# A change to a kernel

A Trainium2 kernel in raw Bass for eight cores. Each change is traced through the code before it is run; then its result is given, and at the end why.

## The inputs

From the reference program:

~~~python
kernel_name = 'mk_recurrent_d1_jaxref_1024_3e0c96'
def setup_inputs(seed: int = 0):
    np.random.seed(seed)
    _w = jnp.asarray
    def _L0_attn_setup():
        import jax, jax.numpy as jnp
        import numpy as np
        B, S, D, H, DOUT = (4, 2048, 1024, 4, 1024)
        key = jax.random.key(seed)
        ks = jax.random.split(key, 11)
        x = jax.random.normal(ks[0], (B, S, D), dtype=jnp.float32)
        phase = jax.random.normal(ks[1], (H, D), dtype=jnp.float32) * 0.02
        sc = 1.0 / np.sqrt(D)
        Wq = jax.random.normal(ks[2], (D, H * D), dtype=jnp.float32) * sc
        bq = jnp.zeros((H * D,), dtype=jnp.float32)
        Wk = jax.random.normal(ks[3], (D, H * D), dtype=jnp.float32) * sc
        bk = jnp.zeros((H * D,), dtype=jnp.float32)
        Wv = jax.random.normal(ks[4], (D, H * D), dtype=jnp.float32) * sc
        bv = jnp.zeros((H * D,), dtype=jnp.float32)
        Wo = jax.random.normal(ks[5], (H * D, DOUT), dtype=jnp.float32) / np.sqrt(H * D)
        bo = jnp.zeros((DOUT,), dtype=jnp.float32)
        return {'x': x, 'phase': phase, 'Wq': Wq, 'bq': bq, 'Wk': Wk, 'bk': bk, 'Wv': Wv, 'bv': bv, 'Wo': Wo, 'bo': bo}
    _L0_attn_in = _L0_attn_setup()
    def _L0_ffn_setup():
        import jax, jax.numpy as jnp
        import numpy as np
        B, T, D = (2, 2048, 1024)
        E, DFF, TOPK = (8, 4096, 2)
        TEMPERATURE = 1.0
        key = jax.random.key(seed)
        k_x, k_w1, k_w2, k_r = jax.random.split(key, 4)
        x = jax.random.normal(k_x, (B, T, D), dtype=jnp.float32)
        W1 = jax.random.normal(k_w1, (E, DFF, D), dtype=jnp.float32) * 0.02
        W2 = jax.random.normal(k_w2, (E, D, DFF), dtype=jnp.float32) * 0.02
        Wr = jax.random.normal(k_r, (E, D), dtype=jnp.float32) * 0.02
        return {'x': x, 'W1': W1, 'W2': W2, 'Wr': Wr}
    _L0_ffn_in = _L0_ffn_setup()
    _d = {
        "L0_attn_x": _L0_attn_in["x"],
        "L0_attn_phase": _L0_attn_in["phase"],
        "L0_attn_Wq": _L0_attn_in["Wq"],
        "L0_attn_bq": _L0_attn_in["bq"],
        "L0_attn_Wk": _L0_attn_in["Wk"],
        "L0_attn_bk": _L0_attn_in["bk"],
        "L0_attn_Wv": _L0_attn_in["Wv"],
        "L0_attn_bv": _L0_attn_in["bv"],
        "L0_attn_Wo": _L0_attn_in["Wo"],
        "L0_attn_bo": _L0_attn_in["bo"],
        "L0_ffn_W1": _L0_ffn_in["W1"],
        "L0_ffn_W2": _L0_ffn_in["W2"],
        "L0_ffn_Wr": _L0_ffn_in["Wr"],
    }
    _x0 = _d["L0_attn_x"]
    _d["L0_attn_x"] = jax.random.normal(jax.random.fold_in(jax.random.key(seed), 1), (2, 8192, 1024), dtype=_x0.dtype)
    del _x0
    return _d
~~~

## The kernel

This version passes the check below. Parts that the changes do not touch are left out, as marked.

~~~python
import contextlib
import numpy as np
import ml_dtypes
import concourse.bass as bass
import concourse.mybir as mybir
from concourse.bass_utils import run_bass_kernel_spmd
F32, BF16 = mybir.dt.float32, mybir.dt.bfloat16
I32 = mybir.dt.int32
AF = mybir.ActivationFunctionType
ALU = mybir.AluOpType
AX = mybir.AxisListType
D = 1024
H = 4
NG = 4
E = 8
NT = 39
NSTEP = 2 * NT
NPAIR = NT
NSLOT = NT * 128
NONE = 16384
RING = 45056
PI2 = 1.5707963267948966
SBUF0 = 16512
def build_program():
    nc = bass.Bass("TRN2", target_bir_lowering=False)
    xf = nc.dram_tensor("xf", [2048, D], F32, kind="ExternalInput").ap()
    xr = nc.dram_tensor("xr", [2048, D], F32, kind="ExternalInput").ap()
    wqk_p = nc.dram_tensor("wqk_p", [8, 128, 8192], F32, kind="ExternalInput").ap()
    wv_p = nc.dram_tensor("wv_p", [8, 128, 4096], F32, kind="ExternalInput").ap()
    wo_p = nc.dram_tensor("wo_p", [2, 8, 128, 2048], F32, kind="ExternalInput").ap()
    wg = nc.dram_tensor("wg", [8192, 8192], F32, kind="ExternalInput").ap()
    wrt_h = nc.dram_tensor("wrt_h", [128, 64], F32, kind="ExternalInput").ap()
    phct_h = nc.dram_tensor("phct_h", [128, 32], F32, kind="ExternalInput").ap()
    bqk_h = nc.dram_tensor("bqk_h", [128, 64], F32, kind="ExternalInput").ap()
    bv_h = nc.dram_tensor("bv_h", [8, 512], F32, kind="ExternalInput").ap()
    bo_h = nc.dram_tensor("bo_h", [1, D], F32, kind="ExternalInput").ap()
    eyeb_h = nc.dram_tensor("eyeb_h", [128, 128], BF16, kind="ExternalInput").ap()
    eyef_h = nc.dram_tensor("eyef_h", [128, 128], F32, kind="ExternalInput").ap()
    tri_h = nc.dram_tensor("tri_h", [128, 256], BF16, kind="ExternalInput").ap()
    rc_h = nc.dram_tensor("rc_h", [128, 184], F32, kind="ExternalInput").ap()
    x_slots = nc.dram_tensor("x_slots", [NSLOT, D], BF16, kind="Internal").ap()
    y_scr = [nc.dram_tensor(f"y_scr{i}", [NSLOT, 512], F32, kind="Internal").ap() for i in range(2)]
    out_d = nc.dram_tensor("out", [2048, D], F32, kind="ExternalOutput").ap()
    ctx = contextlib.ExitStack()
    with ctx:
        psa = lambda name: ctx.enter_context(nc.psum_tensor(name, [128, 512], F32))
        sem = lambda name: ctx.enter_context(nc.semaphore(name=name))
        size = {F32: 4, BF16: 2, I32: 4}
        def at(off, name, cols, dt):
            return nc.alloc_sbuf_tensor_at(name, [128, cols], dt, offset=SBUF0 + off)[:], \
                off + cols * size[dt]
# ... lines 52 to 78 left out
        RA, RB, RC, RD = R, R + 90112, R + 122880, R + 155648
# ... lines 80 to 88 left out
        PR = o
# ... lines 90 to 145 left out
        ew, emask, k128 = rc[:, 0:8], rc[:, 8:72], rc[:, 72:88]
        sio, fk, c8 = rc[:, 88:88 + NSTEP], rc[:, 168:172], rc[:, 176:184]
        o = RD + 12288
        tidx, o = at(o, "tidx", 8 * NPAIR, I32)
# ... lines 150 to 156 left out
        ne, o = at(o, "ne", 16, F32)
        le, o = at(o, "le", NSTEP * 16, F32)
        le2, o = at(o, "le2", 256, F32)
        lne2, o = at(o, "lne2", 256, F32)
# ... lines 161 to 191 left out
        for i in range(2):
            t_, o = at(o, f"hT{i}", 2048, BF16)
            hT.append(t_)
        ys = []
        for i in range(3):
            t_, o = at(o, f"ys{i}", 512, F32)
            ys.append(t_)
        assert o <= RB
        o = RD
# ... lines 201 to 205 left out
        oo = o
        yl = []
        for i in range(2):
            t_, o = at(o, f"yl{i}", 1024, F32)
            yl.append(t_)
        assert o <= RD + 12288
        sco = []
# ... lines 213 to 216 left out
        for i in range(8):
            t_, o = at((RA if i < 4 else RB) + (i % 4) * 8192, f"wv_s{i}", 4096, BF16)
            wv_s.append(t_)
        outT, o = at(RC, "outT", 16384, BF16)
# ... lines 221 to 261 left out
        po = bank[6:8]
        m_sp = sem("misc_sp_landed")
        m_rc = sem("router_consts_landed")
        m_pool = sem("misc_pool_landed")
        m_bo = sem("bo_landed")
        s_cst = sem("consts_set")
        s_trig = sem("sin_cos")
        s_wcl = sem("wcl_steps")
        s_selw = sem("selw_steps")
        s_x = [sem(f"x_landed{i}") for i in range(8)]
        s_ln = sem("ln_steps")
        s_lnv = sem("ln_log_var")
        s_rstd = sem("ln_rstd")
        s_xn = sem("xn_ready")
        s_xtp = sem("xn_transposed")
        s_xte = sem("xT_evicted")
        s_w0 = [sem(f"wqk_first_landed{i}") for i in range(4)]
        s_pan = [sem("wqk_landed0"), sem("wqk_landed1")]
        s_blk = sem("qk_block")
        s_blke = sem("qk_evicted")
        s_prod = sem("prod_ready")
        s_sel = sem("score_sums")
        s_zi = sem("slots_zeroed")
        s_fx = [sem("fx_landed0"), sem("fx_landed1")]
        s_lg = sem("logits_mm")
        s_rt = sem("router_steps")
        s_ged = sem("gate_exp")
        s_pre = sem("ranks_mm")
        s_slot = sem("slots_ready")
        s_tab = sem("run_tables_ready")
        s_disp = sem("rows_dispatched")
        s_xl = [sem(f"slot_rows_landed{i}") for i in range(2)]
        s_wp = [sem(f"weight_piece_landed{i}") for i in range(4)]
        s_hm = sem("h_mm")
        s_sil = sem("h_evicted")
        s_htp = sem("h_transposed")
        s_hte = sem("hT_evicted")
        s_p2 = sem("piece2_used")
        s_ym = sem("y_mm")
        s_ye = sem("y_evicted")
        s_yst = [sem(f"y_stored{i}") for i in range(3)]
        s_yl = [sem("y_reloaded0"), sem("y_reloaded1")]
        s_sco = sem("scores_scaled")
        s_sct = sem("scores_transposed")
        s_atn = sem("scores_copied")
        s_sm = sem("softmax_steps")
        s_exp = sem("softmax_exp")
        s_dg = sem("mixing_diagonals")
        s_wv = [sem(f"wv_landed{i}") for i in range(8)]
        s_bv = [sem(f"bv_landed{i}") for i in range(3)]
        s_v = sem("v_mm")
        s_ve = sem("v_evicted")
        s_o = sem("mixed_mm")
        s_oe = sem("outT_evicted")
        s_wo = [sem(f"wo_landed{i}") for i in range(5)]
        s_wod = sem("wo_slot_done")
        s_wob = sem("wo_bank_done")
        s_yg = [sem("y_gathered0"), sem("y_gathered1")]
        s_yc = sem("y_combine_steps")
        s_gt = sem("gate_silu")
        s_zx = [sem(f"zx_landed{i}") for i in range(4)]
        s_se = sem("s_gated")
        s_fo = sem("out_ready")
        s_od = [sem(f"out_stored{i}") for i in range(4)]
        MISC_SP = 3 * 16
        NU = 32
        NW = 128
        def out_rows(i):
            g, nhf, h = i // 8, (i // 4) % 2, i % 4
            r = h * 512 + g * 128
            return slice(r, r + 128), slice(nhf * 512, (nhf + 1) * 512)
        def combine_at(i):
            return 8 + 3 * i if i < 8 else 4 * i + 1
        half_tile_at = {combine_at(i): i for i in range(8 * NG)}
        def tile_of(i):
            return (i % 4) * 4 + i // 8
        with nc.Block() as block:
            @block.sync
            def _(e):
                def load_slots(i):
                    t = i % NT
                    if i >= 2:
                        e.wait_ge(s_xtp, 32 + i - 1)
                    e.dma_start(out=xl[i % 2],
                                in_=x_slots[t * 128:(t + 1) * 128, :]).then_inc(s_xl[i % 2], 16)
                def reload_y(i):
                    t = i % NT
                    e.wait_ge(s_ye, 2 * (i - 1))
                    for nh in range(2):
                        j = 2 * t + nh
                        e.wait_ge(s_yst[j % 3], 16 * (j // 3 + 1))
                        e.dma_start(out=yl[i % 2][:, nh * 512:(nh + 1) * 512],
                                    in_=y_scr[nh][t * 128:(t + 1) * 128, :]).then_inc(s_yl[i % 2], 16)
                def store_y(i):
                    t = i % NT
                    for nh in range(2):
                        j = 2 * i + nh
                        e.wait_ge(s_ye, j + 1)
                        e.dma_start(out=y_scr[nh][t * 128:(t + 1) * 128, :],
                                    in_=ys[j % 3]).then_inc(s_yst[j % 3], 16)
                def load_x(i):
                    if i >= 4:
                        e.wait_ge(s_od[i % 4], 16 * (i // 4))
                    rows, cols = out_rows(i)
                    e.dma_start(out=zx[i % 4], in_=xr[rows, cols]).then_inc(s_zx[i % 4], 16)
                def store_out(i):
                    rows, cols = out_rows(i)
                    e.wait_ge(s_fo, i + 1)
                    e.dma_start(out=out_d[rows, cols], in_=zx[i % 4]).then_inc(s_od[i % 4], 16)
                def finish_group(g):
                    for i in range(g * 8, g * 8 + 4):
                        store_out(i)
                    for i in range(g * 8 + 4, g * 8 + 8):
                        load_x(i)
                    for i in range(g * 8 + 4, g * 8 + 8):
                        store_out(i)
                    if g < NG - 1:
                        for i in range(g * 8 + 8, g * 8 + 12):
                            load_x(i)
                e.dma_start(out=x_st[0], in_=xf[0:128, :]).then_inc(s_x[0], 16)
                e.dma_start(out=phcc, in_=phct_h[:, :]).then_inc(m_sp, 16)
                e.dma_start(out=bqk, in_=bqk_h[:, :]).then_inc(m_sp, 16)
                e.dma_start(out=eyeb, in_=eyeb_h[:, :]).then_inc(m_sp, 16)
                for n in range(1, 8):
                    e.dma_start(out=x_st[n], in_=xf[n * 128:(n + 1) * 128, :]).then_inc(s_x[n], 16)
                e.dma_start(out=eyef, in_=eyef_h[:, :]).then_inc(m_rc, 16)
                e.dma_start(out=tri, in_=tri_h[:, :]).then_inc(m_rc, 16)
                e.dma_start(out=rc, in_=rc_h[:, :]).then_inc(m_rc, 16)
                for n in range(8, 16):
                    e.wait_ge(s_xn, n - 7)
                    e.dma_start(out=x_st[n % 8],
                                in_=xf[n * 128:(n + 1) * 128, :]).then_inc(s_x[n % 8], 16)
                for r in range(16):
                    if r >= 2:
                        e.wait_ge(s_xn, 16 + r - 1)
                    e.dma_start(out=fx[r % 2],
                                in_=xr[r * 128:(r + 1) * 128, :]).then_inc(s_fx[r % 2], 16)
                    if r == 4:
                        e.wait_ge(s_cst, 3)
                        for a in range(3):
                            e.dma_start(
                                out=x_slots[a * 1664:(a + 1) * 1664, :]
                                .rearrange("(n p) c -> p n c", p=128),
                                in_=zero.unsqueeze(1).broadcast_to([128, 13, 1024])
                            ).then_inc(s_zi, 16)
                e.wait_ge(s_disp, 512)
                load_slots(0)
                load_slots(1)
                load_slots(2)
                load_slots(3)
                for i in range(NSTEP):
                    if i + 4 < NSTEP:
                        load_slots(i + 4)
                    store_y(i)
                    if NT <= i + 2 < NSTEP:
                        reload_y(i + 2)
                e.wait_ge(s_ym, NSTEP)
                for g in range(NG):
                    for dc in range(8):
                        k = g * 8 + dc
                        if k >= 3:
                            e.wait_ge(s_ve, 4 * (k - 2))
                        e.dma_start(out=bvp[k % 3],
                                    in_=bv_h[dc:dc + 1, :].broadcast_to([128, 512])
                                    ).then_inc(s_bv[k % 3], 16)
                        if k == 2:
                            for i in range(4):
                                load_x(i)
                        if g > 0 and dc == 1:
                            finish_group(g - 1)
                finish_group(NG - 1)
                for i in range(4):
                    e.wait_ge(s_od[i], 16 * 8)
            @block.gpsimd
            def _(e):
                last_row = e.to_reg(8191)
                def ask_ahead(w):
                    for k in range(4):
                        if w == 0:
                            e.wait_ge(s_wp[k], 16)
                        elif k < 2:
                            e.wait_ge(s_hm, 8 * (w - 1) + 4 * k + 4)
                        elif k == 2:
                            e.wait_ge(s_p2, w)
                        else:
                            e.wait_ge(s_ym, 2 * w)
                        for place in range(2):
                            c = w * 8 + k * 2 + place
                            b = RING * (1 - place)
                            e.indirect_dma_start(
                                out=wp[k][:, b:b + 8192], out_offset=None, in_=wg[:, :],
                                in_offset=bass.IndirectOffsetOnAxis(ap=tidx[:, c:c + 1], axis=0),
                                bounds_check=last_row, oob_is_err=False).then_inc(s_wp[k], 16)
                def first_weights(k):
                    e.indirect_dma_start(
                        out=wp[k][:, RING:RING + 8192], out_offset=None, in_=wg[:, :],
                        in_offset=bass.IndirectOffsetOnAxis(ap=idx0[:, k:k + 1], axis=0)
                    ).then_inc(s_wp[k], 16)
                def gather_y(i):
                    t = tile_of(i)
                    if i >= 2:
                        e.wait_ge(s_gt, i - 1)
                    for dst, sl in ((ya, slot1), (yb, slot2)):
                        e.indirect_dma_start(
                            out=dst[i % 2], out_offset=None, in_=y_scr[(i // 4) % 2][:, :],
                            in_offset=bass.IndirectOffsetOnAxis(ap=sl[:, t:t + 1], axis=0)
                        ).then_inc(s_yg[i % 2], 16)
                def wo_panel(q):
                    r = q - 5
                    if r >= 0 and r % 8 < 7:
                        e.wait_ge(s_wod, 7 * (r // 8) + r % 8 + 1)
                    elif r >= 0:
                        e.wait_ge(s_wob, 4 * (r // 8 + 1))
                    e.dma_start(out=wo_s[q % 5],
                                in_=wo_p[(q // 8) % 2, q % 8]).then_inc(s_wo[q % 5], 16)
                for i in range(4):
                    e.dma_start(out=wqk0[:, i * 2048:(i + 1) * 2048],
                                in_=wqk_p[0, :, i * 2048:(i + 1) * 2048]).then_inc(s_w0[i], 16)
                e.dma_start(out=wrt_s, in_=wrt_h[:, :]).then_inc(m_pool, 16)
                e.wait_ge(s_xn, 6)
                e.dma_start(out=wqk1, in_=wqk_p[1]).then_inc(s_pan[1], 16)
                for p in range(2, 8):
                    e.wait_ge(s_blk, 32 * (p - 1))
                    e.dma_start(out=wqk[p % 2], in_=wqk_p[p]).then_inc(s_pan[p % 2], 16)
                e.wait_ge(s_zi, 48)
                e.wait_ge(s_slot, 2)
                for t in range(16):
                    if t % 4 == 0 and t > 0:
                        e.wait_ge(s_blk, 8 * (24 + t // 4))
                    for sl in (slot1, slot2):
                        e.indirect_dma_start(
                            out=x_slots[:, :],
                            out_offset=bass.IndirectOffsetOnAxis(ap=sl[:, t:t + 1], axis=0),
                            in_=fn[t], in_offset=None).then_inc(s_disp, 16)
                e.wait_ge(s_tab, 3)
                first_weights(2)
                first_weights(3)
                e.wait_ge(s_disp, 512)
                first_weights(0)
                first_weights(1)
                e.wait_ge(s_sel, NU)
                for w in range(NPAIR):
                    ask_ahead(w)
                e.wait_ge(s_hm, 8 * NPAIR)
                for p in range(3):
                    e.dma_start(out=wv_s[p], in_=wv_p[p]).then_inc(s_wv[p], 16)
                e.wait_ge(s_ym, NSTEP)
                e.dma_start(out=bo_r[0:1, :], in_=bo_h[:, :]).then_inc(m_bo, 16)
                for i in range(3):
                    e.wait_ge(s_yst[i], 16 * (2 * NSTEP // 3))
                gather_y(0)
                gather_y(1)
                e.dma_start(out=wv_s[3], in_=wv_p[3]).then_inc(s_wv[3], 16)
                for p in range(4, 8):
                    e.dma_start(out=wv_s[p], in_=wv_p[p]).then_inc(s_wv[p], 16)
                    gather_y(p - 2)
                for q in range(5):
                    wo_panel(q)
                gather_y(6)
                gather_y(7)
                for q in range(5, 16):
                    wo_panel(q)
                for g in range(1, NG):
                    gather_y(g * 8)
                    gather_y(g * 8 + 1)
                    for q in range(g * 16, g * 16 + 5):
                        wo_panel(q)
                    for i in range(g * 8 + 2, g * 8 + 8):
                        gather_y(i)
                    for q in range(g * 16 + 5, g * 16 + 16):
                        wo_panel(q)
            @block.tensor
            def _(e):
                def transpose8(n, xn):
                    if n > 0:
                        e.wait_ge(s_xte, n)
                    for c in range(8):
                        i = e.transpose(xtp[:, c * 128:(c + 1) * 128],
                                        xn[:, c * 128:(c + 1) * 128], eyeb)
                    i.then_inc(s_xtp, 1)
                def slot_transposes(i):
                    e.wait_ge(s_xl[i % 2], 16 * (i // 2 + 1))
                    if i >= 2:
                        e.wait_ge(s_hte, 8 * (i // 2))
                    transpose8(32 + i, xl[i % 2])
                def logits(r):
                    if r == 0:
                        e.wait_ge(m_pool, 16)
                    e.wait_ge(s_xte, 16 + r + 1)
                    for dc in range(8):
                        i = e.matmul(rb[:, r * 8:(r + 1) * 8],
                                     xTr[r % 2][:, dc * 128:(dc + 1) * 128],
                                     wrt_s[:, dc * 8:(dc + 1) * 8],
                                     start=(dc == 0), stop=(dc == 7))
                    i.then_inc(s_lg, 1)
                def ranks():
                    e.wait_ge(s_rt, 13)
                    e.matmul(rb[:, 128:264], tri[:, 0:128], a17[:, 0:136], start=True, stop=False)
                    for s in range(1, 17):
                        i = e.matmul(rb[:, 128 + s * 8:264], tri[:, 128:256], a17[:, 0:(17 - s) * 8],
                                     start=False, stop=(s == 16))
                    i.then_inc(s_pre, 1)
                def score_sums(u):
                    pan, g = u // 4, u % 4
                    e.wait_ge(s_prod, 4 * (u + 1))
                    for gg in range(4):
                        for h in range(4):
                            c = ((pan * 4 + h) * 4 + gg) * 32
                            i = e.matmul(sc[g][32 * h:32 * h + 32, :], selw[:, c:c + 32],
                                         prod[(u * 4 + h) % 8][:, gg * 512:(gg + 1) * 512],
                                         start=(pan == 0 and gg == 0),
                                         stop=(pan == 7 and gg == 3))
                    i.then_inc(s_sel, 1)
                cols = [b * 512 for b in range(16)]
                def take_place(i):
                    r = e.alloc_register(f"place{i}")
                    e.reg_load(r, roff[0:1, i:i + 1])
                    v = e.snap(r, donate=True, min_val=0, max_val=RING)
                    return r, [v + b if b else v for b in cols]
                def leave_place(r, at):
                    for a in at:
                        e.free_register(e.lower_val(a * 2))
                    e.free_register(r)
                def weights(k, v):
                    return wp[k][:, bass.ds(v, 512)]
                def free_address(k, at, n):
                    v = at[n]
                    if k == 0 and n:
                        e.free_register(e.lower_val(v))
                    e.free_register(e.lower_val(v * 2 + (SBUF0 + RA + k * 16384)))
# ... lines 592 to 607 left out
                def hidden_transposes(t, q):
                    hq = 8 * t + q
                    e.wait_ge(s_sil, hq + 1)
                    if hq >= 2:
                        e.wait_ge(s_hte, hq - 1)
                    for f in range(4):
                        m = e.transpose(htp[q % 2][:, f * 128:(f + 1) * 128],
                                        hs[q % 2][:, f * 128:(f + 1) * 128], eyeb)
                    m.then_inc(s_htp, 1)
                def outputs(t, q, ats):
# ... lines 618 to 620 left out
                    if c == 0 and i >= 2:
                        e.wait_ge(s_ye, 2 * (i - 1))
                    if q % 4 == 0:
                        e.wait_ge(s_wp[2 + q // 4], 16 * (1 + 2 * (t + 1)))
                    for f in range(4):
                        for nh in range(2):
                            n = (c % 2) * 8 + f * 2 + nh
                            m = e.matmul(yk[2 * x + nh][:],
                                         hT[x][:, c * 512 + f * 128:c * 512 + (f + 1) * 128],
                                         weights(2 + c // 2, ats[x][n]),
# ... lines 631 to 636 left out
                def score_transposes():
                    for g in range(NG):
                        e.wait_ge(s_sco, g + 1)
                        for t in range(4):
                            i = e.transpose(sc[g][:, t * 128:(t + 1) * 128],
                                            sco[g][:, t * 128:(t + 1) * 128], eyef)
                        i.then_inc(s_sct, 1)
                    e.wait_ge(s_atn, 4)
                def expert_pair(t, places):
# ... lines 646 to 664 left out
                    leave_place(r0, at0)
                    following = [take_place(2 * t + 2)] if t + 1 < NPAIR else []
                    outputs(t, 7, ats)
                    leave_place(r1, at1)
# ... lines 669 to 671 left out
                def value(w):
# ... lines 673 to 676 left out
                    if w < 2:
                        e.wait_ge(s_sil, 8 * NPAIR)
                    else:
                        e.wait_ge(s_ve, w - 1)
                    for din in range(8):
# ... lines 682 to 686 left out
                def mix(w):
                    n, j = (w // 32) * 4 + w % 4, w % 4
                    e.wait_ge(s_ve, w + 1)
                    e.wait_ge(s_dg, n + 1)
                    if w >= 2:
                        e.wait_ge(s_oe, w - 1)
                    for gg in range(4):
                        i = e.matmul(po[w % 2][:], v_sb[w % 4][:, gg * 128:(gg + 1) * 128],
                                     dg[:, j * 2048 + gg * 512:j * 2048 + (gg + 1) * 512],
                                     start=(gg == 0), stop=(gg == 3))
                    i.then_inc(s_o, 1)
                def project_out(g):
                    for nhf in range(2):
                        for h in range(4):
                            k = (g * 2 + nhf) * 4 + h
                            if k == 0:
                                e.wait_ge(m_bo, 16)
                                e.wait_ge(s_ye, 2 * NSTEP)
                            if k >= 4:
                                e.wait_ge(s_se, k - 3)
                            e.matmul(sc[h][:], ones[0:1, :], bo_r[0:1, nhf * 512:(nhf + 1) * 512],
                                     start=True, stop=False)
                        for dc in range(8):
                            q = g * 16 + nhf * 8 + dc
                            e.wait_ge(s_wo[q % 5], 16 * (q // 5 + 1))
                            if nhf == 0:
                                e.wait_ge(s_oe, g * 32 + dc * 4 + 4)
                            order = [(j, h) for j in range(4) for h in range(4)] if dc < 7 else \
                                [(j, h) for h in range(4) for j in range(4)]
                            for j, h in order:
# ... lines 717 to 720 left out
                                if dc == 7 and j == 3 and h < 3:
                                    i.then_inc(s_wob, 1)
                            i.then_inc(s_wob if dc == 7 else s_wod, 1)
                e.wait_ge(m_sp, MISC_SP)
                for n in range(4):
                    e.wait_ge(s_xn, n + 1)
                    transpose8(n, xn_b[n % 4])
                for u in range(NU):
                    pan, g = u // 4, u % 4
                    for b in range(8):
                        k = u * 8 + b
                        if pan == 0 and g == 0 and b % 2 == 0:
                            e.wait_ge(s_w0[b // 2], 16)
                        elif pan > 0 and g == 0 and b == 0:
                            e.wait_ge(s_pan[pan % 2], 16 * ((pan + 1) // 2 if pan % 2 else pan // 2))
                        if pan == 0 and b == 0:
                            e.wait_ge(s_xte, 4 * (g + 1))
# ... lines 738 to 779 left out
                def evict_xT(n):
                    e.wait_ge(s_xtp, n + 1)
                    e.copy(xT.rearrange("p (c t) -> p c t", t=2048)[:, :, n * 128:(n + 1) * 128],
                           xtp.rearrange("p (c t) -> p c t", c=8)).then_inc(s_xte, 1)
                def evict_xTr(r):
                    e.wait_ge(s_xtp, 16 + r + 1)
                    if r >= 2:
                        e.wait_ge(s_lg, r - 1)
                    e.copy(xTr[r % 2], xtp).then_inc(s_xte, 1)
                def evict_xTs(i):
                    e.wait_ge(s_xtp, 32 + i + 1)
                    e.copy(xTs[i % 4], xtp).then_inc(s_xte, 1)
                def inverse_std(n):
                    e.wait_ge(s_ln, 2 * n + 2)
                    e.activation(lnv[:, n % 4:n % 4 + 1], mv[:, 2 * (n % 4) + 1:2 * (n % 4) + 2],
                                 AF.Ln, bias=epsc[:, 0:1]).then_inc(s_lnv, 1)
                    e.wait_ge(s_lnv, n + 1)
                    e.activation(rstd[:, n % 4:n % 4 + 1], lnv[:, n % 4:n % 4 + 1],
                                 AF.Exp, scale=-0.5).then_inc(s_rstd, 1)
# ... lines 799 to 859 left out
            def _(e):
                def stats(n, xs, xsem, xval):
                    b = bst[:, 16 * (n % 2):16 * (n % 2) + 12]
                    e.wait_ge(xsem, xval)
                    e.bn_stats(b[:, 0:6], xs[:, 0:512])
                    e.bn_stats(b[:, 6:12], xs[:, 512:1024]).then_inc(s_ln, 1)
                    e.wait_ge(s_ln, 2 * n + 1)
                    e.bn_aggr(mv[:, 2 * (n % 4):2 * (n % 4) + 2], b).then_inc(s_ln, 1)
                def norm(n, xs, xn):
                    e.wait_ge(s_rstd, n + 1)
                    if 4 <= n < 16:
                        e.wait_ge(s_xtp, n - 3)
                    e.tensor_scalar(xn, xs, mv[:, 2 * (n % 4):2 * (n % 4) + 1],
                                    rstd[:, n % 4:n % 4 + 1], ALU.subtract,
                                    ALU.mult).then_inc(s_xn, 1)
                def stats_f(n):
                    stats(n, x_st[n % 8], s_x[n % 8], 16 * (n // 8 + 1))
                def norm_f(n):
                    norm(n, x_st[n % 8], xn_b[n % 4])
                def products(u):
                    for h in range(4):
                        e.wait_ge(s_blke, u * 8 + 4 + h + 1)
                        if h == 0 and u >= 2:
                            e.wait_ge(s_sel, u - 1)
                        e.tensor_mul(
                            prod[(u * 4 + h) % 8].rearrange("p (g t) -> p g t", g=4),
                            qk[u % 2][:, (4 + h) * 512:(5 + h) * 512].unsqueeze(1)
                            .broadcast_to([128, 4, 512]),
                            qk[u % 2][:, 0:2048].rearrange("p (g t) -> p g t", g=4)
                        ).then_inc(s_prod, 1)
# ... lines 890 to 892 left out
                def top_two():
# ... lines 894 to 906 left out
                    e.wait_ge(s_rt, 6)
                    e.scalar_tensor_tensor(lg2, oh1, -3.0e38, lg, ALU.mult, ALU.add).then_inc(s_rt, 1)
                    e.wait_ge(s_rt, 7)
                    e.reduce_max(m2, te(lg2), AX.X).then_inc(s_rt, 1)
# ... lines 911 to 921 left out
                def place_rows():
# ... lines 923 to 945 left out
                    e.scalar_tensor_tensor(te(ps2), over_t(bex), 128.0, te(pos[:, 0:128]),
                                           ALU.mult, ALU.add).then_inc(s_rt, 1)
                    e.wait_ge(s_rt, 24)
                    e.tensor_mul(oh1, oh1, ps2).then_inc(s_rt, 1)
# ... lines 950 to 959 left out
                def runs():
                    e.tensor_copy(ev[:, 0:7], bin_[:, 0:7])
                    e.memset(ev[:, 7:8], float(NT))
                    e.tensor_scalar_add(ev[:, 8:15], bin_[:, 0:7], float(NT))
                    e.memset(ev[:, 15:16], float(NSTEP)).then_inc(s_rt, 1)
                    e.memset(sv[:, 0:1], 0.0)
                    e.wait_ge(s_rt, 29)
                    e.tensor_copy(sv[:, 1:16], ev[:, 0:15]).then_inc(s_rt, 1)
                    e.tensor_tensor(by_v(le), all_v(ev, NSTEP), each(sio, NSTEP),
                                    ALU.is_le).then_inc(s_rt, 1)
                    e.tensor_tensor(by_v(le2), all_v(ev, 16), each(ev, 16), ALU.is_le).then_inc(s_rt, 1)
# ... lines 971 to 974 left out
                    e.wait_ge(s_rt, 35)
                    e.tensor_mul(by_v(le), by_v(le), all_v(ne, NSTEP)).then_inc(s_rt, 1)
                    e.tensor_mul(by_v(lne2), by_v(le2), all_v(ne, 16)).then_inc(s_rt, 1)
                    e.wait_ge(s_rt, 37)
                    e.memset(ordr[:, NSTEP:80], 0.0)
                    e.reduce_sum(ordr[:, 0:NSTEP], by_v(le), AX.X).then_inc(s_rt, 1)
                    e.reduce_sum(ordr[:, 80:96], by_v(lne2), AX.X).then_inc(s_rt, 1)
                def windows():
                    e.wait_ge(s_rt, 39)
                    e.tensor_copy(ordi, ordr).then_inc(s_rt, 1)
                    e.tensor_scalar(wi[:, 0:16], sv, 1.0, 2.0, ALU.add, ALU.max)
                    e.tensor_copy(wi[:, 16:32], ev).then_inc(s_rt, 1)
                    e.wait_ge(s_rt, 41)
# ... lines 988 to 993 left out
                    e.tensor_scalar(z[:, 0:16], nxt, 512.0, -float(NONE),
                                    ALU.mult, ALU.add).then_inc(s_rt, 1)
                    e.wait_ge(s_rt, 47)
                    e.tensor_scalar(roff[:, 0:NSTEP], par[:, 0:NSTEP], -float(RING), float(RING),
                                    ALU.mult, ALU.add).then_inc(s_tab, 1)
                    e.tensor_mul(okn, okn, ne).then_inc(s_rt, 1)
                    tr = trg.rearrange("p (k v) -> p k v", k=4)
                    e.tensor_tensor(tr, all_v(wf[:, 0:16], 4), each(fk, 4), ALU.add).then_inc(s_rt, 1)
                    e.wait_ge(s_rt, 49)
                    e.tensor_mul(z[:, 0:16], z[:, 0:16], okn).then_inc(s_rt, 1)
                    e.tensor_tensor(tr, tr, all_v(wf[:, 16:32], 4), ALU.min).then_inc(s_rt, 1)
                    e.wait_ge(s_rt, 51)
                    e.tensor_mul(z[:, 32:48], z[:, 0:16], par[:, 80:96]).then_inc(s_rt, 1)
                    e.tensor_tensor(hit.rearrange("p (w c) -> p w c", c=64),
                                    trg.unsqueeze(1).broadcast_to([128, NPAIR, 64]),
                                    sio[:, 0:NPAIR].unsqueeze(2).broadcast_to([128, NPAIR, 64]),
                                    ALU.is_equal).then_inc(s_rt, 1)
                    e.wait_ge(s_rt, 53)
                    e.tensor_sub(z[:, 16:32], z[:, 0:16], z[:, 32:48]).then_inc(s_rt, 1)
                def weight_rows():
                    n = NPAIR * 4
                    e.wait_ge(s_rt, 54)
                    e.tensor_mul(by_v(hz0), by_v(hit), all_v(z[:, 16:32], n)).then_inc(s_rt, 1)
                    e.wait_ge(s_rt, 55)
                    e.tensor_mul(by_v(hit), by_v(hit), all_v(z[:, 32:48], n)).then_inc(s_rt, 1)
                    e.wait_ge(s_rt, 56)
                    at_place = rows.rearrange("p (c a) -> p c a", a=2)
                    e.reduce_sum(at_place[:, :, 0], by_v(hz0), AX.X).then_inc(s_rt, 1)
                    e.reduce_sum(at_place[:, :, 1], by_v(hit), AX.X).then_inc(s_rt, 1)
                    e.tensor_scalar(cur0[:, 1:2], cur0[:, 0:1], 512.0, -float(NONE),
                                    ALU.mult, ALU.add).then_inc(s_rt, 1)
                    e.wait_ge(s_rt, 59)
                    e.tensor_tensor(tidx.rearrange("p (w c) -> p w c", c=8),
                                    rows.rearrange("p (w c) -> p w c", c=8),
                                    c8.unsqueeze(1).broadcast_to([128, NPAIR, 8]),
                                    ALU.add).then_inc(s_tab, 1)
                    e.tensor_scalar_add(idx0[:, 0:4], c8.rearrange("p (k c) -> p k c", c=2)[:, :, 0],
                                        cur0[:, 1:2]).then_inc(s_tab, 1)
                def evict_hT(t, q):
                    x, c = ((0, 0), (0, 1), (1, 0), (1, 1), (0, 2), (0, 3), (1, 2), (1, 3))[q]
                    e.wait_ge(s_htp, 8 * t + q + 1)
                    e.tensor_copy(hT[x][:, c * 512:(c + 1) * 512],
                                  htp[q % 2][:, 0:512]).then_inc(s_hte, 1)
                def evict_y(i):
                    e.wait_ge(s_ym, i + 1)
                    if i >= NT:
                        e.wait_ge(s_yl[i % 2], 32 * ((i - NT) // 2 + 1))
                    for nh in range(2):
                        j = 2 * i + nh
                        if j >= 3:
                            e.wait_ge(s_yst[j % 3], 16 * (j // 3))
                        p = yk[2 * (i % 2) + nh][:]
                        if i < NT:
                            e.tensor_copy(ys[j % 3], p).then_inc(s_ye, 1)
                        else:
                            e.tensor_add(ys[j % 3], yl[i % 2][:, nh * 512:(nh + 1) * 512],
                                         p).then_inc(s_ye, 1)
                def evict_v(w):
                    k = w // 4
                    e.wait_ge(s_v, w + 1)
                    if w % 4 == 0:
                        e.wait_ge(s_bv[k % 3], 16 * (k // 3 + 1))
                    if w >= 4:
                        e.wait_ge(s_o, w - 3)
                    e.tensor_add(v_sb[w % 4], pv[w % 2][:], bvp[k % 3]).then_inc(s_ve, 1)
                def combine_y(i):
                    t = tile_of(i)
                    e.wait_ge(s_yg[i % 2], 32 * (i // 2 + 1))
                    e.tensor_scalar_mul(ya[i % 2], ya[i % 2], gate1[:, t:t + 1]).then_inc(s_yc, 1)
                    e.wait_ge(s_yc, 2 * i + 1)
                    e.scalar_tensor_tensor(ya[i % 2], yb[i % 2], gate2[:, t:t + 1], ya[i % 2],
                                           ALU.mult, ALU.add).then_inc(s_yc, 1)
                def diagonals(g):
                    if g > 0:
                        e.wait_ge(s_o, 32 * g)
                    for j in range(4):
                        n = g * 4 + j
                        e.tensor_mul(
                            dg[:, j * 2048:(j + 1) * 2048].rearrange("p (a t) -> p a t", a=16),
                            eyeb.unsqueeze(1).broadcast_to([128, 16, 128]),
                            atn[:, n * 16:(n + 1) * 16].unsqueeze(2).broadcast_to([128, 16, 128])
                        ).then_inc(s_dg, 1)
                def gate_s(g):
                    for nhf in range(2):
                        for h in range(4):
                            i = g * 8 + nhf * 4 + h
                            e.wait_ge(s_wob, i + 1)
                            e.wait_ge(s_gt, i + 1)
                            e.tensor_mul(gT[i % 8], gT[i % 8], sc[h][:]).then_inc(s_se, 1)
                        for h in range(4):
                            i = g * 8 + nhf * 4 + h
                            e.wait_ge(s_se, i + 1)
                            e.wait_ge(s_zx[i % 4], 16 * (i // 4 + 1))
                            e.tensor_add(zx[i % 4], zx[i % 4], gT[i % 8]).then_inc(s_fo, 1)
                e.memset(pi2c, PI2).then_inc(s_cst, 1)
                e.memset(epsc, 1e-5).then_inc(s_cst, 1)
                e.memset(zero, 0.0).then_inc(s_cst, 1)
                e.memset(a17, 0.0)
# ... lines 1092 to 1134 left out
                        runs()
                    if u == 25:
                        windows()
                    if u == 26:
                        weight_rows()
                e.wait_ge(s_sel, NU)
                for g in range(NG):
                    e.tensor_scalar_mul(sco[g], sc[g][:], 1.0 / 32.0).then_inc(s_sco, 1)
                for q in range(7):
                    evict_hT(0, q)
                for g in range(NG):
                    e.wait_ge(s_sct, g + 1)
                    e.tensor_copy(
                        atn[:, g * 64:(g + 1) * 64].rearrange("p (t a h) -> p t h a", t=4, a=4),
                        sc[g][:].rearrange("p (t h c) -> p t h c", t=4, h=4)[:, :, :, 0:4]
                    ).then_inc(s_atn, 1)
                e.wait_ge(s_atn, 4)
                a3 = atn.rearrange("p (n a h) -> p n h a", n=16, a=4)
                e3 = ate.rearrange("p (n a h) -> p n h a", n=16, a=4)
                m3 = smx.rearrange("p (n h) -> p n h", n=16).unsqueeze(3).broadcast_to([128, 16, 4, 4])
                r3 = zr.rearrange("p (n h) -> p n h", n=16).unsqueeze(3).broadcast_to([128, 16, 4, 4])
                e.reduce_max(smx, a3, AX.X).then_inc(s_sm, 1)
                e.wait_ge(s_sm, 1)
                e.tensor_sub(a3, a3, m3).then_inc(s_sm, 1)
                evict_hT(0, 7)
                evict_y(0)
                evict_y(1)
                e.wait_ge(s_exp, 1)
                e.reduce_sum(zs, e3, AX.X).then_inc(s_sm, 1)
                e.wait_ge(s_sm, 3)
                e.reciprocal(zr, zs).then_inc(s_sm, 1)
                e.wait_ge(s_sm, 4)
                e.tensor_mul(a3, e3, r3).then_inc(s_sm, 1)
                for t in range(1, NPAIR):
                    for q in range(8):
                        evict_hT(t, q)
                    evict_y(2 * t)
                    evict_y(2 * t + 1)
                e.wait_ge(s_sm, 5)
                e.wait_ge(s_ye, 2 * NSTEP)
                diagonals(0)
                for w in range(NW):
                    evict_v(w)
                    if w % 32 == 0 and w > 0:
                        diagonals(w // 32)
                        gate_s(w // 32 - 1)
                    if w in half_tile_at:
                        combine_y(half_tile_at[w])
                gate_s(NG - 1)
    return nc
_prog_cache = {}
def kernel(L0_attn_x, L0_attn_phase, L0_attn_Wq, L0_attn_bq, L0_attn_Wk, L0_attn_bk,
           L0_attn_Wv, L0_attn_bv, L0_attn_Wo, L0_attn_bo, L0_ffn_W1, L0_ffn_W2, L0_ffn_Wr):
    x = np.ascontiguousarray(np.asarray(L0_attn_x, dtype=np.float32))
    assert x.shape == (2, 8192, 1024)
    f32 = lambda a: np.asarray(a, np.float32)
    heads = lambda W: f32(W).reshape(8, 128, 4, 8, 128).transpose(3, 1, 2, 0, 4)
    wqk_p = np.ascontiguousarray(
        np.concatenate([heads(L0_attn_Wk), heads(L0_attn_Wq)], axis=2).reshape(8, 128, 8192))
    wv_p = np.ascontiguousarray(
        f32(L0_attn_Wv).reshape(8, 128, 4, 8, 128).transpose(3, 1, 0, 2, 4).reshape(8, 128, 4096))
    wo_p = np.ascontiguousarray(
        f32(L0_attn_Wo).reshape(4, 8, 128, 2, 512).transpose(3, 1, 2, 0, 4).reshape(2, 8, 128, 2048))
    w1g = f32(L0_ffn_W1).reshape(8, 2, 2, 2, 512, 8, 128).transpose(1, 0, 2, 6, 3, 5, 4)
    w2g = f32(L0_ffn_W2).reshape(8, 1024, 2, 2, 8, 128).transpose(2, 0, 3, 5, 4, 1)
    wg = np.ascontiguousarray(np.concatenate(
        [w1g.reshape(2, 8, 2, 128, 8192), w2g.reshape(2, 8, 2, 128, 8192)], axis=2)
        .reshape(8192, 8192))
    wrt_h = np.ascontiguousarray(
        f32(L0_ffn_Wr).T.reshape(8, 128, 8).transpose(1, 0, 2).reshape(128, 64))
    cols = lambda v: f32(v).reshape(32, 128).T
    phct_h = np.ascontiguousarray(cols(f32(L0_attn_phase).reshape(4096)))
    bqk_h = np.ascontiguousarray(np.concatenate([cols(L0_attn_bk), cols(L0_attn_bq)], axis=1))
    bv_h = np.ascontiguousarray(f32(L0_attn_bv).reshape(4, 8, 128).transpose(1, 0, 2).reshape(8, 512))
    bo_h = np.ascontiguousarray(f32(L0_attn_bo).reshape(1, 1024))
    eyeb_h = np.eye(128, dtype=ml_dtypes.bfloat16)
    eyef_h = np.eye(128, dtype=np.float32)
    tri_h = np.concatenate([np.triu(np.ones((128, 128)), 1), np.ones((128, 128))],
                           axis=1).astype(ml_dtypes.bfloat16)
    rc_h = np.zeros((128, 184), np.float32)
    rc_h[:, 0:8] = 8 - np.arange(8)
    rc_h[:, 8:72] = np.tril(np.ones((8, 8)), -1).reshape(1, 64)
    rc_h[:, 72:88] = 128 * np.arange(16)
# ... lines 1218 to 1224 left out
    for core in range(8):
# ... lines 1226 to 1239 left out
    for core in range(8):
# ... lines 1241 to 1246 left out
~~~

## The check

Each version is built for the chip and then run in the instruction-level simulator with its race detector on. The run must end, and the outputs must be finite and agree with the reference within bounds. A version can fail by a data race, a semaphore race, a deadlock, NaN or inf, wrong values, a read of memory that it has not written, or a refusal by the build. The simulator fills memory that was never written with NaN and refuses most reads of bytes that still belong to an earlier tile. The race detector takes semaphore waits and drains, with what follows from them, as order. Queue order serves between TensorE's matmuls and transposes, except in the row-tile case below; on another engine it does not order a compute instruction's write after an earlier compute instruction's read, whatever the distance. It also counts as data races, when nothing orders them, two engines on one PSUM bank and 32-partition quadrant, reads included; two matmuls from different row tiles of one tiling mode into one bank and quadrant; and two Pool instructions in which different Q7 cores both read or both write the same 16 partitions, the cores being counted from each operand's start partition. A wait on an engine's compute instruction covers its earlier compute instructions. Most reads of SBUF or PSUM bytes last written under another tensor's name are refused, padding included.

## Change 1, to the kernel above

~~~diff
--- before.py
+++ after.py
@@ -300,7 +300,7 @@
         s_ym = sem("y_mm")
         s_ye = sem("y_evicted")
         s_yst = [sem(f"y_stored{i}") for i in range(3)]
-        s_yl = [sem("y_reloaded0"), sem("y_reloaded1")]
+        s_yad = [sem(f"y_added{i}") for i in range(3)]
         s_sco = sem("scores_scaled")
         s_sct = sem("scores_transposed")
         s_atn = sem("scores_copied")
@@ -344,14 +344,6 @@
                         e.wait_ge(s_xtp, 32 + i - 1)
                     e.dma_start(out=xl[i % 2],
                                 in_=x_slots[t * 128:(t + 1) * 128, :]).then_inc(s_xl[i % 2], 16)
-                def reload_y(i):
-                    t = i % NT
-                    e.wait_ge(s_ye, 2 * (i - 1))
-                    for nh in range(2):
-                        j = 2 * t + nh
-                        e.wait_ge(s_yst[j % 3], 16 * (j // 3 + 1))
-                        e.dma_start(out=yl[i % 2][:, nh * 512:(nh + 1) * 512],
-                                    in_=y_scr[nh][t * 128:(t + 1) * 128, :]).then_inc(s_yl[i % 2], 16)
                 def store_y(i):
                     t = i % NT
                     for nh in range(2):
@@ -412,9 +404,8 @@
                 for i in range(NSTEP):
                     if i + 4 < NSTEP:
                         load_slots(i + 4)
-                    store_y(i)
-                    if NT <= i + 2 < NSTEP:
-                        reload_y(i + 2)
+                    if i < NT:
+                        store_y(i)
                 e.wait_ge(s_ym, NSTEP)
                 for g in range(NG):
                     for dc in range(8):
@@ -452,6 +443,14 @@
                                 out=wp[k][:, b:b + 8192], out_offset=None, in_=wg[:, :],
                                 in_offset=bass.IndirectOffsetOnAxis(ap=tidx[:, c:c + 1], axis=0),
                                 bounds_check=last_row, oob_is_err=False).then_inc(s_wp[k], 16)
+                def add_y(i):
+                    t = i - NT
+                    for nh in range(2):
+                        j, j0 = 2 * i + nh, 2 * t + nh
+                        e.wait_ge(s_yst[j0 % 3], 16 * (j0 // 3 + 1))
+                        e.wait_ge(s_ye, j + 1)
+                        e.dma_start(out=y_scr[nh][t * 128:(t + 1) * 128, :], in_=ys[j % 3],
+                                    accum_op=ALU.add).then_inc(s_yad[j % 3], 16)
                 def first_weights(k):
                     e.indirect_dma_start(
                         out=wp[k][:, RING:RING + 8192], out_offset=None, in_=wg[:, :],
@@ -502,13 +501,18 @@
                 e.wait_ge(s_sel, NU)
                 for w in range(NPAIR):
                     ask_ahead(w)
+                    for i in (2 * w - 2, 2 * w - 1):
+                        if i >= NT:
+                            add_y(i)
                 e.wait_ge(s_hm, 8 * NPAIR)
                 for p in range(3):
                     e.dma_start(out=wv_s[p], in_=wv_p[p]).then_inc(s_wv[p], 16)
+                add_y(NSTEP - 2)
+                add_y(NSTEP - 1)
                 e.wait_ge(s_ym, NSTEP)
                 e.dma_start(out=bo_r[0:1, :], in_=bo_h[:, :]).then_inc(m_bo, 16)
                 for i in range(3):
-                    e.wait_ge(s_yst[i], 16 * (2 * NSTEP // 3))
+                    e.wait_ge(s_yad[i], 16 * (2 * NT // 3))
                 gather_y(0)
                 gather_y(1)
                 e.dma_start(out=wv_s[3], in_=wv_p[3]).then_inc(s_wv[3], 16)
@@ -1036,18 +1040,14 @@
                                   htp[q % 2][:, 0:512]).then_inc(s_hte, 1)
                 def evict_y(i):
                     e.wait_ge(s_ym, i + 1)
-                    if i >= NT:
-                        e.wait_ge(s_yl[i % 2], 32 * ((i - NT) // 2 + 1))
                     for nh in range(2):
                         j = 2 * i + nh
-                        if j >= 3:
+                        if 3 <= j < 2 * NT + 3:
                             e.wait_ge(s_yst[j % 3], 16 * (j // 3))
+                        elif j >= 3:
+                            e.wait_ge(s_yad[j % 3], 16 * ((j - 2 * NT) // 3))
                         p = yk[2 * (i % 2) + nh][:]
-                        if i < NT:
-                            e.tensor_copy(ys[j % 3], p).then_inc(s_ye, 1)
-                        else:
-                            e.tensor_add(ys[j % 3], yl[i % 2][:, nh * 512:(nh + 1) * 512],
-                                         p).then_inc(s_ye, 1)
+                        e.tensor_copy(ys[j % 3], p).then_inc(s_ye, 1)
                 def evict_v(w):
                     k = w // 4
                     e.wait_ge(s_v, w + 1)
@@ -1173,6 +1173,8 @@
                 e.wait_ge(s_sm, 5)
                 e.wait_ge(s_ye, 2 * NSTEP)
                 diagonals(0)
+                for i in range(3):
+                    e.wait_ge(s_yad[i], 16 * (2 * NT // 3))
                 for w in range(NW):
                     evict_v(w)
                     if w % 32 == 0 and w > 0:
~~~

### Trace

1. The diff, hunk by hunk.
 - Semaphores: `s_yl` (two) goes and `s_yad` (three) comes.
 - Sync: `reload_y` is removed, and `store_y(i)` runs only for `i < NT`.
 - Pool: new `add_y(i)`, an accumulating DMA from `ys[j % 3]` into `y_scr[nh]`, on `s_yad[j % 3]`.
 - Pool main line: `add_y` after each `ask_ahead(w)`, the last two after three `wv_s` loads; the wait before `gather_y(0)` becomes `s_yad[i] >= 16 * (2 * NT // 3)`.
 - Vector: `evict_y` always copies the bank to `ys`; its waits are split between `s_yst` and `s_yad`.
 - Vector: three `s_yad` waits after `diagonals(0)`.

2. Coverage. NT = 39, NSTEP = 78. Sync stores i = 0..38, so j = 0..77. The Pool loop adds `(2w-2, 2w-1)` where i >= 39: w = 20 gives 39 alone, w = 21 gives 40 and 41, w = 38 gives 74 and 75, and the tail gives 76 and 77. Each of 39..77 occurs once. 2*NT = 78 is divisible by 3, so each `s_yst` gets 26 increments of 16 and each `s_yad` also gets 26. The final wait 16*26 = 416 is exactly the total. An old wait of 16*52 on `s_yst` would never be met now; the only printed one was replaced.

3. Is `ys` rewritten while a DMA reads it? `evict_y` for j = 3 waits `s_yst[0] >= 16`, store 0. For j = 78 it waits `s_yst[0] >= 16*26`, and store 75 is the 26th there. For j = 80, `s_yst[2] >= 416`, store 77. For j = 81 it waits `s_yad[0] >= 16*((81-78)//3)` = 16, the add of j = 78. For j = 120: 16*14, and add 117 is number (117-78)//3+1 = 14. For j = 155: `s_yad[2] >= 16*25`, and add 152 is number 25. Every rewrite follows the transfer three back. In the other direction `e.wait_ge(s_ye, j + 1)` stands before each DMA that reads `ys`.

4. Can partial increments of two DMAs fill one wait? The Trainium skill's DMA page warns that a 16-multiple can be met early when two DMAs in flight share a semaphore. Add j+3 waits `s_ye >= j+4`; that copy waited for add j in full. Hence only one transfer is in flight on each `s_yad`, and the same holds for `s_yst`. Only Pool DMAs increment `s_yad`; only Sync ones increment `s_yst`.

5. Is the accumulate legal and ordered? Accumulating during a DMA belongs to the GpSimd queue, where `add_y` issues it. Both sides are F32 [128, 512], the source in SBUF and the destination in DRAM. The same page says that an accumulate reads its destination and writes it later, so earlier writers must have landed. For i = 39, t = 0, j0 = 0: `s_yst[0] >= 16`, store 0. For i = 77, t = 38, j0 = 76 and 77: `s_yst[1]` and `s_yst[2] >= 416`. Those are the stores of the very rows `t * 128` in `y_scr[nh]`. Each row block is added to once, so no two accumulates meet. The destination has been written in full by the store, under its own name.

6. Are gathers after the adds? Pool waits all three `s_yad` at 416 before `gather_y(0)`, so the indirect reads of `y_scr` see both passes. The value is first pass plus second pass in fp32, as the removed `tensor_add` formed it.

7. Can Pool, now blocking on `s_ye`, starve the weights it must itself fetch? After `ask_ahead(w)`, whose last piece waits `s_ym >= 2w`, it issues adds for tiles 2w-2 and 2w-1, up to `s_ye >= 4w`. All matmuls of those tiles are finished by then. Vector must evict j = 4w-4..4w-1. Those need adds 4w-7..4w-4: 4w-7, 4w-6 and 4w-5 were issued in the previous trip, and 4w-4 is issued first in this one, after `s_ye >= 4w-3`. At w = 21, j = 80..83: eviction 80 needs only `s_yst`, 81 needs add 78 (w = 20), 82 needs add 79, 83 needs add 80, issued before add 83. No eviction of tile 2w-1 sits behind pair w work in Vector's queue, since `evict_hT(t, q)` for a later pair comes after `evict_y(2t + 1)`.

8. Does TensorE close the circle? Within `ask_ahead(w)`, `s_ym >= 2w` needs the outputs of tile 2w-1, which wait `s_ye >= 2(i-1)` = 4w-4, so j up to 4w-5, which needs add 4w-8. That is tile 2w-4, issued after `ask_ahead(w-1)`. Even if the hidden part of pair w is interleaved early in `expert_pair` (left out in part), Pool stands only on evictions of pair w-1, reached without pair w. No cycle among printed lines.

9. The tail. After `s_hm >= 312`, three `wv_s` loads go out, then `add_y(76)` and `add_y(77)`, up to `s_ye >= 156`. Vector reaches 156 using adds up to 152, plus adds 150 to 152 of tiles 75 and 76: j = 152 is tile 76, issued once `s_ye >= 153`. Eviction 155 follows it. Vector's added wait at 416 comes after `s_ye >= 156` is already met, so Pool has all it needs for the last adds.

10. Waits removed from Sync. `reload_y` waited `s_ye` and `s_yst` for reading `y_scr` into `yl`; now that read is gone, and `yl` has no printed access left. `store_y` for i >= 39 waited `s_ye`. Does `load_slots` need it? Its own `e.wait_ge(s_xtp, 32 + i - 1)` proves that the transposes of `xl` i-2 are done, which is the slot being overwritten, and also keeps one load in flight per `s_xl`.

11. The old Sync had seen `s_ye >= 156` before the first `bvp` and `zx` loads; now it has seen `s_ym >= 78`. Their addresses are in left-out lines. What Vector does between is the last evictions: PSUM reads, plus `ys` writes. Overlap with `ys` would already have clashed in the passing version, because Sync never waited for its final stores' reads of `ys` before those loads. Overlap with `yl` now meets no access. Earlier Vector work is covered: `s_ym` 78 implies TensorE saw `s_ye >= 152`, and the transposed hidden copies through `s_hte`.

12. `dg`, `v_sb`, `ya` against pending adds reading `ys`. `diagonals(0)` runs before the new wait; formerly it ran with the last three stores equally pending, one in each `ys` buffer, and a `dg` over any of them would have raced. `evict_v` now follows `s_yad` 416. `ya` and `yb` are written by Pool after the same wait. `wv_s[3]` onward also comes after it.

13. `evict_y` copies PSUM F32 to SBUF F32 on Vector, legal. No SBUF allocation grows. One semaphore is added: about 103 are in use. Left-out parts of `outputs`, `value` and the Scalar block cannot be checked for further use of the changed names.

14. No fault found. The riskiest new access is the accumulate into `y_scr` behind another queue's store; `e.wait_ge(s_yst[j0 % 3], 16 * (j0 // 3 + 1))` closes it, and the reuse of `ys` is closed by the `s_yad` wait in `evict_y`. What remains is an unseen alias for `bvp` or `zx`. The forecast is a pass.

Verdict before the run: it passes the check (chance of passing: 87 in 100).

### Result

The version passed the check. It also gave the right result on a Trainium2 chip.

## Why change 1 passed

A near version failed with a data race:

~~~text
RaceCondition: Single-core race (core 0)
WRITE(v_sb0_198) without proper synchronization with prior op READ(ys1_174) that updates y_added1 to 416, but this WRITE only waited on y_added1 >= 400. The prior op is SDMA packets on SWDGE queue 0 (qPoolDynamic) engines 0,1,2,3,4,5,6,7,8,9,10,11,12,13,14,15 (#439 on engine 0).
Prior Instruction I-1596 :  PL DMACopy out=[dt.float32@y_scr0_set+2490368:[[512, 128], [1, 512]]] in=[dt.float32@ys1_174_set:[[512, 128], [1, 512]]] queue=qPoolDynamic mode=Copy oob_is_err=True cce_op=AluOpType.add single_packet=False ant_dge_precooked=False  update:S[y_added1]+=16
[cut]
~~~

From that version to this one:

~~~diff
--- before.py
+++ after.py
@@ -1174,4 +1174,6 @@
                 e.wait_ge(s_ye, 2 * NSTEP)
                 diagonals(0)
+                for i in range(3):
+                    e.wait_ge(s_yad[i], 16 * (2 * NT // 3))
                 for w in range(NW):
                     evict_v(w)
~~~

The tightest place is the handover of `ys` memory to `v_sb`, which the near run's message shows overlapping. The last add from `ys[1]` is j = 154 (tile 77, t = 38: 38·128·512 = 2490368, the offset in the message). In the near version Vector's last wait on that semaphore stands in `evict_y` before j = 154: 16·((154−78)//3) = 400, which covers the add before it. `e.wait_ge(s_ye, 2 * NSTEP)` covers copies, not the adds that read them. The two added lines raise the wait to 16·26 = 416 before `evict_v`. Without them the message reports `WRITE(v_sb0_198)` that "only waited on y_added1 >= 400".

Pool's own 416 wait does not help: `wv_p` is split by dc, and panels 0 to 2 are requested before it, so value 0 likely needs no later load (`value` is partly left out).

In the kernel before the change the last `ys` readers were Sync stores ahead of the `bvp` loads on one queue. `evict_v(0)` waits on `s_bv[0]`, and the Trainium skill's DMA page says a later descriptor's completion means an earlier one on that engine and queue has finished reading. This was likely the protection. Moving the reads to Pool's queue lost it. The rule, from the message and the check: an overlapping write must be ordered after the DMA's read.

The trace in hindsight. Step 12 decided it, with "`evict_v` now follows `s_yad` 416", though step 14 ranked the `y_scr` accumulate as riskier. Step 14 is false where it says that the reuse of `ys` is closed by the `s_yad` wait in `evict_y`: that wait covers reuse by later copies, and leaves the last add from `ys[1]` open against `v_sb`, as the near run showed.

Step 11 claims too much in "would already have clashed in the passing version": `ys` and `v_sb` did share bytes there without a clash, and the Sync loads stood behind the stores on one queue, where on the same engine a later completion covers earlier reads. Absence of a clash therefore did not exclude overlap of `bvp` with `ys`. The pass settles that doubt and the `zx` one for the checker.

The other counts hold: 26 increments per semaphore, 416, 400 before j = 155, 103 semaphores. Steps 8, 11 and 13 rested partly on left-out lines.

To carry over. When a buffer's last DMA reads move from one queue to another, look for a later write to the same bytes that was ordered only through the old queue, and check that the writer now waits for the new semaphore's full total.
